# Residual-mix accumulation group reordered in the TensorE stream, with retimed warm-up matmuls, in a recurrent post-layernorm block kernel

A Trainium2 kernel in raw Bass, reviewed for correctness before it was run.

## The reference

~~~python
import numpy as np
import jax
import jax.numpy as jnp
def _softmax(x, axis=-1):
    return jax.nn.softmax(x, axis=axis)
def _gelu(x):
    return jax.nn.gelu(x, approximate=True)
def _silu(x):
    return jax.nn.silu(x)
def _sigmoid(x):
    return jax.nn.sigmoid(x)
def _layernorm(x, axis=-1, eps=1e-05):
    m = jnp.mean(x, axis=axis, keepdims=True)
    v = jnp.var(x, axis=axis, keepdims=True)
    return (x - m) / jnp.sqrt(v + eps)
def _scatter_add(tgt, idx, src, axis=0):
    return tgt.at[idx].add(src)
def _segment_sum(src, seg, n):
    return jax.ops.segment_sum(src, seg, n)
kernel_name = 'mk_seq_postln_d1_jaxref_r8_d81b5e'
def setup_inputs(seed: int=0):
    np.random.seed(seed)
    _w = jnp.asarray
    def _L0_attn_setup():
        import jax, jax.numpy as jnp
        import numpy as np
        D_MODEL = 128
        D_STATE = 128
        BATCH = 8
        SEQ = 512
        key = jax.random.key(seed)
        ks = jax.random.split(key, 10)
        s = 0.1
        return {'x': jax.random.normal(ks[0], (BATCH, SEQ, D_MODEL), dtype=jnp.float32), 'Wi': jax.random.normal(ks[1], (D_STATE, D_MODEL), dtype=jnp.float32) * 0.02, 'bi': jnp.zeros((D_STATE,), dtype=jnp.float32), 'Ws': jax.random.normal(ks[2], (D_STATE, D_MODEL), dtype=jnp.float32) * 0.02, 'bs': jnp.zeros((D_STATE,), dtype=jnp.float32), 'Wo': jax.random.normal(ks[3], (D_MODEL, D_STATE), dtype=jnp.float32) * 0.02, 'bo': jnp.zeros((D_MODEL,), dtype=jnp.float32), 'A': jax.random.normal(ks[4], (D_STATE, D_STATE), dtype=jnp.float32) * s, 'B': jax.random.normal(ks[5], (D_STATE, D_STATE), dtype=jnp.float32) * s, 'C': jax.random.normal(ks[6], (D_STATE, D_STATE), dtype=jnp.float32) * s}
    _L0_attn_in = _L0_attn_setup()
    def _L0_ffn_setup():
        import jax, jax.numpy as jnp
        import numpy as np
        DIM = 128
        HIDDEN = 384
        SCALE = 1.0 / 127.0
        def _dequant(w_int, dtype):
            return w_int.astype(dtype) * jnp.asarray(SCALE, dtype)
        key = jax.random.key(seed)
        k_x, k_g, k_u, k_d = jax.random.split(key, 4)
        x = jax.random.normal(k_x, (4, 256, DIM), dtype=jnp.float32)
        w_gate = jax.random.randint(k_g, (HIDDEN, DIM), -127, 128, dtype=jnp.int32)
        w_up = jax.random.randint(k_u, (HIDDEN, DIM), -127, 128, dtype=jnp.int32)
        w_down = jax.random.randint(k_d, (DIM, HIDDEN), -127, 128, dtype=jnp.int32)
        return {'x': x, 'w_gate': w_gate, 'w_up': w_up, 'w_down': w_down}
    _L0_ffn_in = _L0_ffn_setup()
    _d = {'L0_attn_x': _L0_attn_in['x'], 'L0_attn_Wi': _L0_attn_in['Wi'], 'L0_attn_bi': _L0_attn_in['bi'], 'L0_attn_Ws': _L0_attn_in['Ws'], 'L0_attn_bs': _L0_attn_in['bs'], 'L0_attn_Wo': _L0_attn_in['Wo'], 'L0_attn_bo': _L0_attn_in['bo'], 'L0_attn_A': _L0_attn_in['A'], 'L0_attn_B': _L0_attn_in['B'], 'L0_attn_C': _L0_attn_in['C'], 'L0_ffn_w_gate': _L0_ffn_in['w_gate'], 'L0_ffn_w_up': _L0_ffn_in['w_up'], 'L0_ffn_w_down': _L0_ffn_in['w_down']}
    _x0 = _d['L0_attn_x']
    _d['L0_attn_x'] = jax.random.normal(jax.random.fold_in(jax.random.key(seed), 1), (8, 512, 128), dtype=_x0.dtype)
    del _x0
    return _d
def reference(L0_attn_x, L0_attn_Wi, L0_attn_bi, L0_attn_Ws, L0_attn_bs, L0_attn_Wo, L0_attn_bo, L0_attn_A, L0_attn_B, L0_attn_C, L0_ffn_w_gate, L0_ffn_w_up, L0_ffn_w_down):
    def _L0_attn_ref(x, Wi, bi, Ws, bs, Wo, bo, A, B, C):
        import jax, jax.numpy as jnp
        import numpy as np
        D_MODEL = 128
        D_STATE = 128
        BATCH = 8
        SEQ = 512
        u = jnp.einsum('bsd,nd->bsn', x, Wi) + bi
        sp = jnp.einsum('bsd,nd->bsn', x, Ws) + bs
        def step(state, inp):
            u_t, sp_t = inp
            state = jnp.tanh(state @ A.T + u_t @ B.T) + sp_t
            y_t = state @ C.T
            return (state, y_t)
        state0 = jnp.zeros((x.shape[0], A.shape[0]), dtype=x.dtype)
        _, ys = jax.lax.scan(step, state0, (u.transpose(1, 0, 2), sp.transpose(1, 0, 2)))
        ys = ys.transpose(1, 0, 2)
        out = jnp.einsum('bsn,dn->bsd', ys, Wo) + bo
        return out
    def _L0_ffn_ref(x, w_gate, w_up, w_down):
        import jax, jax.numpy as jnp
        import numpy as np
        DIM = 128
        HIDDEN = 384
        SCALE = 1.0 / 127.0
        def _dequant(w_int, dtype):
            return w_int.astype(dtype) * jnp.asarray(SCALE, dtype)
        wg = _dequant(w_gate, x.dtype)
        wu = _dequant(w_up, x.dtype)
        wd = _dequant(w_down, x.dtype)
        gate = jnp.einsum('bsd,hd->bsh', x, wg)
        up = jnp.einsum('bsd,hd->bsh', x, wu)
        h = jax.nn.silu(gate) * up
        return jnp.einsum('bsh,dh->bsd', h, wd)
    x = L0_attn_x
    x = _layernorm(x + _L0_attn_ref(x, L0_attn_Wi, L0_attn_bi, L0_attn_Ws, L0_attn_bs, L0_attn_Wo, L0_attn_bo, L0_attn_A, L0_attn_B, L0_attn_C), axis=-1)
    x = _layernorm(x + _L0_ffn_ref(x, L0_ffn_w_gate, L0_ffn_w_up, L0_ffn_w_down), axis=-1)
    return x
_drawn_inputs = setup_inputs
def setup_inputs(seed=0):
    import zlib
    import numpy as np
    out = dict(_drawn_inputs(seed))
    spreads = {'L0_attn_bi': (0.0, 0.1), 'L0_attn_bs': (0.0, 0.1), 'L0_attn_bo': (0.0, 0.1)}
    factors = {}
    for name, (base, spread) in spreads.items():
        noise = np.random.default_rng([zlib.crc32(name.encode()), seed]).standard_normal(out[name].shape)
        drawn = base * np.exp(spread * noise) if base else spread * noise
        out[name] = jnp.asarray(drawn.astype(out[name].dtype))
    for name, factor in factors.items():
        out[name] = (out[name] * factor).astype(out[name].dtype)
    return out
~~~

## The kernel before

This version passed the check below.

~~~python
import concourse.bass as bass
from concourse import mybir
from contextlib import ExitStack
BATCH, SEQ, D, HIDDEN = 8, 512, 128, 384
STEPS = 16
BLK = STEPS * BATCH
NBLK = SEQ // STEPS
HT = HIDDEN // D
EPS = 1e-5
SCALE = 1.0 / 127.0
RSQRT_MAGIC = 0x5F3759DF - 0x40000000 - 0x00400000
NEWTON = 3
X_CHUNKS = [(0, 2 * BLK), (2 * BLK, SEQ * BATCH)]
TAIL_WARM = 8
WARM = 448
def post_ln_recurrent_block(nc, x_t, w_chain, w_out, bo_row, w_gate_up, w_down, out):
    fp32, int32 = mybir.dt.float32, mybir.dt.int32
    ALU = mybir.AluOpType
    TANH = mybir.ActivationFunctionType.Tanh
    ctx = ExitStack()
    with ctx:
        def sb(name, shape, dt=fp32):
            return ctx.enter_context(nc.sbuf_tensor(name, shape, dt))
        def bank(name):
            return ctx.enter_context(nc.psum_tensor(name, [128, 512], fp32))
        def sem(name):
            return ctx.enter_context(nc.semaphore(name))
        x_sb = sb("x_sb", [D, SEQ * BATCH])
        wc = sb("wc", [D, 4 * D + 2])
        A_T, B_T, Wi, Ws = (wc[:, i * D:(i + 1) * D] for i in range(4))
        bs_col, bi_col = wc[:, 4 * D:4 * D + 1], wc[:, 4 * D + 1:4 * D + 2]
        wo = sb("wo", [D, 2 * D])
        C, Wo_T = wo[:, 0:D], wo[:, D:2 * D]
        bo_sb = sb("bo_sb", [1, D])
        wgu_int = sb("wgu_int", [D, 2 * HIDDEN], int32)
        wd_int = sb("wd_int", [D, HT * D], int32)
        wgu = sb("wgu", [D, 2 * HIDDEN])
        wd = sb("wd", [D, HT * D])
        prev_x_T = sb("prev_x_T", [D, 2 * D])
        AWs_T, BWi_T = prev_x_T[:, 0:D], prev_x_T[:, D:2 * D]
        WoC_T = sb("WoC_T", [D, D])
        mix_x_T = sb("mix_x_T", [D, D])
        bias_rows = sb("bias_rows", [1, 3 * D])
        Abs_row, Bbi_row, z_bias = (bias_rows[0:1, i * D:(i + 1) * D] for i in range(3))
        out_bias = sb("out_bias", [1, D])
        warm = sb("warm", [128, 512], mybir.dt.bfloat16)
        ones = sb("ones", [128, BLK])
        ident = sb("ident", [128, 128])
        x_blk = sb("x_blk", [D, 2, BLK])
        h = sb("h", [D, 2, BLK])
        x1 = sb("x1", [BLK, 2, D])
        x1_T = sb("x1_T", [D, BLK])
        th = sb("th", [D, HT, BLK])
        gt = sb("gt", [D, HT, BLK])
        hid = sb("hid", [D, HT, BLK])
        y = sb("y", [BLK, 2, D])
        stats = sb("stats", [BLK, 2, 6])
        mv = sb("mv", [BLK, 2, 2])
        rs = sb("rs", [BLK, 2, 3])
        pre = [bank("pre_even"), bank("pre_odd")]
        mix_ps, x1T_ps, gate_ps, up_ps, down_ps = (
            bank(n) for n in ("mix_ps", "x1T_ps", "gate_ps", "up_ps", "down_ps"))
        warm_ps = bank("warm_ps")
        last_gate = [pre[0], pre[1], gate_ps]
        last_up = [up_ps, x1T_ps, mix_ps]
        wc_loaded, wo_loaded, ffn_loaded = sem("wc_loaded"), sem("wo_loaded"), sem("ffn_loaded")
        x_loaded = [sem(f"x_loaded{i}") for i in range(len(X_CHUNKS))]
        warm_ready = sem("warm_ready")
        consts_ready = sem("consts_ready")
        products = sem("products")
        folded = sem("folded")
        weights_ready = sem("weights_ready")
        x_blk_ready = sem("x_blk_ready")
        x_blk_used = sem("x_blk_used")
        z_ready = sem("z_ready")
        h_ready = sem("h_ready")
        mix_ready = sem("mix_ready")
        x1_ready = sem("x1_ready")
        x1T_ready, x1T_copied = sem("x1T_ready"), sem("x1T_copied")
        gate_ready, up_ready = sem("gate_ready"), sem("up_ready")
        th_ready = sem("th_ready")
        hid_ready = sem("hid_ready")
        down_ready = sem("down_ready")
        y_ready = sem("y_ready")
        y_stored = [sem("y_stored_even"), sem("y_stored_odd")]
        dve_step = sem("dve_step")
        LAST = NBLK - 1
        block = ctx.enter_context(nc.Block())
        @block.sync
        def _(sp):
            sp.dma_start(wc[:], w_chain[:, :]).then_inc(wc_loaded, 16)
            sp.dma_start(wo[:], w_out[:, :]).then_inc(wo_loaded, 16)
            sp.dma_start(bo_sb[:], bo_row[:, :]).then_inc(wo_loaded, 16)
            a, b = X_CHUNKS[1]
            sp.dma_start(x_sb[:, a:b], x_t[:, a:b]).then_inc(x_loaded[1], 16)
            def store(k, parity):
                sp.wait_ge(y_ready, k + 1)
                sp.dma_start(out[bass.ds(k * BLK, BLK), :], y[:, parity, :]).then_inc(y_stored[parity], 16)
            with nc.sync.Fori(0, NBLK // 2) as j:
                store(j * 2, 0)
                store(j * 2 + 1, 1)
            for parity in range(2):
                sp.wait_ge(y_stored[parity], 16 * (NBLK // 2))
        @block.gpsimd
        def _(pool):
            nc.gpsimd.memset(ones[:], 1.0).then_inc(consts_ready, 1)
            pool.wait_ge(consts_ready, 1)
            nc.gpsimd.affine_select(out=ident[:], in_=ones[:], compare_op=ALU.is_equal, fill=0.0,
                                    base=0, pattern=[[-1, 128]],
                                    channel_multiplier=1).then_inc(consts_ready, 1)
            def copy_x(k, parity, first=False):
                if not first:
                    pool.wait_ge(x_blk_used, k - 1)
                nc.gpsimd.tensor_copy(x_blk[:, parity, :],
                                      x_sb[:, bass.ds(k * BLK, BLK)]).then_inc(x_blk_ready, 1)
            pool.wait_ge(x_loaded[0], 16)
            copy_x(0, 0, first=True)
            copy_x(1, 1, first=True)
            pool.wait_ge(x_loaded[1], 16)
            with nc.gpsimd.Fori(1, NBLK // 2) as j:
                copy_x(j * 2, 0)
                copy_x(j * 2 + 1, 1)
        @block.scalar
        def _(act):
            a, b = X_CHUNKS[0]
            act.dma_start(x_sb[:, a:b], x_t[:, a:b]).then_inc(x_loaded[0], 16)
            act.dma_start(wgu_int[:], w_gate_up[:, :]).then_inc(ffn_loaded, 16)
            act.dma_start(wd_int[:], w_down[:, :]).then_inc(ffn_loaded, 16)
            def chain_tanh(k, i, parity):
                act.wait_ge(z_ready, k * STEPS + i + 1)
                nc.scalar.activation(h[:, parity, i * BATCH:(i + 1) * BATCH],
                                     pre[parity][:, i * BATCH:(i + 1) * BATCH],
                                     TANH).then_inc(h_ready, 1)
            def gate_tanh(k, j, gate_ps=gate_ps, tile=0):
                act.wait_ge(gate_ready, k + 1 + tile)
                nc.scalar.activation(th[:, j, :], gate_ps[:, j * BLK:(j + 1) * BLK], TANH,
                                     scale=0.5).then_inc(th_ready, 1)
            def period(k, parity, ffn=True):
                for i in range(STEPS):
                    chain_tanh(k, i, parity)
                    if ffn and 12 <= i < 12 + HT:
                        gate_tanh(k - 1, i - 12)
            period(0, 0, ffn=False)
            period(1, 1)
            with nc.scalar.Fori(1, NBLK // 2 - 1) as j:
                period(j * 2, 0)
                period(j * 2 + 1, 1)
            period(LAST - 1, 0)
            period(LAST, 1)
            for j in range(HT):
                gate_tanh(LAST, j, gate_ps=last_gate[j], tile=j)
        @block.tensor
        def _(pe):
            mm = nc.tensor.matmul
            def chain_step(k, i, parity):
                at = i * BATCH
                rhs = h[:, parity, at - BATCH:at] if i else h[:, 1 - parity, BLK - BATCH:BLK]
                pe.wait_ge(h_ready, k * STEPS + i)
                mm(pre[parity][:, at:at + BATCH], A_T, rhs, start=False, stop=True,
                   skip_group_check=True).then_inc(z_ready, 1)
            def pre_x(k, parity):
                mm(pre[parity][:, 0:BLK], BWi_T, x_sb[:, bass.ds(k * BLK, BLK)],
                   start=True, stop=False, skip_group_check=True)
            def pre_prev_x(k, parity):
                mm(pre[parity][:, 0:BLK], AWs_T, x_sb[:, bass.ds(k * BLK - BATCH, BLK)],
                   start=False, stop=False, skip_group_check=True)
            def pre_bias(parity):
                mm(pre[parity][:, 0:BLK], z_bias, ones[0:1, :], start=False, stop=True,
                   skip_group_check=True)
            def keep_warm(columns):
                mm(warm_ps[:, 0:columns], warm[:, 0:128], warm[:, 0:columns], start=True, stop=True)
            def mix_x(k, parity, first=False):
                if not first:
                    pe.wait_ge(x1_ready, k)
                pe.wait_ge(x_blk_ready, k + 1)
                mm(mix_ps[:, 0:D], x_blk[:, parity, :], mix_x_T[:], start=True,
                   stop=False).then_inc(x_blk_used, 1)
                mm(mix_ps[:, 0:D], ones[0:1, :], out_bias[:], start=False, stop=False)
            def mix_h(parity):
                mm(mix_ps[:, 0:D], h[:, parity, :], WoC_T[:], start=False,
                   stop=True).then_inc(mix_ready, 1)
            def transpose_x1(k, parity):
                pe.wait_ge(x1_ready, k + 1)
                nc.tensor.transpose(x1T_ps[:, 0:BLK], x1[:, parity, :],
                                    ident[:]).then_inc(x1T_ready, 1)
            def gate(k, j, gate_ps=gate_ps, each=False):
                pe.wait_ge(x1T_copied, k + 1)
                last = mm(gate_ps[:, j * BLK:(j + 1) * BLK], wgu[:, j * D:(j + 1) * D], x1_T[:],
                          start=True, stop=True)
                if each or j == HT - 1:
                    last.then_inc(gate_ready, 1)
            def up(j, up_ps=up_ps, each=False):
                last = mm(up_ps[:, j * BLK:(j + 1) * BLK], wgu[:, HIDDEN + j * D:HIDDEN + (j + 1) * D],
                          x1_T[:], start=True, stop=True)
                if each or j == HT - 1:
                    last.then_inc(up_ready, 1)
            def residual(k, first=False):
                if not first:
                    pe.wait_ge(y_ready, k)
                mm(down_ps[:, 0:D], x1_T[:], ident[:], start=True, stop=False)
            def down(k, j, tile=0):
                pe.wait_ge(hid_ready, k + 1 + tile)
                last = mm(down_ps[:, 0:D], hid[:, j, :], wd[:, j * D:(j + 1) * D],
                          start=False, stop=(j == HT - 1))
                if j == HT - 1:
                    last.then_inc(down_ready, 1)
            def period(k, parity, ffn_down=2, nxt=True):
                for i in range(STEPS):
                    chain_step(k, i, parity)
                    if i == 7:
                        keep_warm(512)
                        keep_warm(128)
                    elif i == 15:
                        keep_warm(WARM - 64)
                    else:
                        keep_warm(WARM)
                    if i == 0:
                        mix_h(1 - parity)
                    if i == 1 and nxt:
                        pre_x(k + 1, 1 - parity)
                    if i == 2 and nxt:
                        pre_prev_x(k + 1, 1 - parity)
                    if i == 3 and nxt:
                        pre_bias(1 - parity)
                    if i == 4 and ffn_down:
                        residual(k - 2, first=(ffn_down == 1))
                    if 5 <= i < 5 + HT and ffn_down:
                        down(k - 2, i - 5)
                    if i == 8:
                        transpose_x1(k - 1, 1 - parity)
                    if 9 <= i < 9 + HT:
                        gate(k - 1, i - 9)
                    if 12 <= i < 12 + HT:
                        up(i - 12)
                    if i == STEPS - 1:
                        mix_x(k, parity)
            pe.wait_ge(warm_ready, 1)
            for _ in range(6):
                keep_warm(512)
            pe.wait_ge(wc_loaded, 16)
            mm(gate_ps[:, 0:D], Wi, B_T, start=True, stop=True)
            mm(gate_ps[:, D:2 * D], Ws, A_T, start=True, stop=True).then_inc(products, 1)
            mm(mix_ps[0:1, 0:D], bs_col, A_T, start=True, stop=True)
            mm(mix_ps[0:1, D:2 * D], bi_col, B_T, start=True, stop=True).then_inc(products, 1)
            keep_warm(512)
            pe.wait_ge(folded, 1)
            pe.wait_ge(x_loaded[0], 16)
            mm(pre[0][:, 0:BLK], BWi_T, x_sb[:, 0:BLK], start=True, stop=False, skip_group_check=True)
            mm(pre[0][:, BATCH:BLK], AWs_T, x_sb[:, 0:BLK - BATCH], start=False, stop=False,
               skip_group_check=True)
            pe.wait_ge(folded, 2)
            pe.wait_ge(consts_ready, 2)
            mm(pre[0][:, BATCH:BLK], Abs_row, ones[0:1, 0:BLK - BATCH], start=False, stop=False,
               skip_group_check=True)
            mm(pre[0][:, 0:BLK], Bbi_row, ones[0:1, :], start=False, stop=True,
               skip_group_check=True).then_inc(z_ready, 1)
            for i in range(1, STEPS):
                chain_step(0, i, 0)
                keep_warm(WARM if i in (1, 5, 9, 11, 15) else 512)
                if i == 1:
                    pre_x(1, 1)
                if i == 2:
                    pre_prev_x(1, 1)
                if i == 3:
                    pe.wait_ge(folded, 3)
                    pre_bias(1)
                if i == 5:
                    pe.wait_ge(wo_loaded, 32)
                    mm(gate_ps[:, 0:D], C, Wo_T, start=True, stop=True).then_inc(products, 1)
                if i == 9:
                    pe.wait_ge(folded, 4)
                    mm(up_ps[:, 0:D], Ws, WoC_T[:], start=True, stop=True).then_inc(products, 1)
                if i == 11:
                    mm(down_ps[0:1, 0:D], bs_col, WoC_T[:], start=True, stop=False)
                    mm(down_ps[0:1, 0:D], ones[0:1, 0:1], bo_sb[:], start=False,
                       stop=True).then_inc(products, 1)
            pe.wait_ge(folded, 6)
            mix_x(0, 0, first=True)
            pe.wait_ge(x_loaded[1], 16)
            pe.wait_ge(weights_ready, 2)
            period(1, 1, ffn_down=0)
            period(2, 0, ffn_down=1)
            period(3, 1)
            with nc.tensor.Fori(2, NBLK // 2 - 1) as j:
                period(j * 2, 0)
                period(j * 2 + 1, 1)
            period(LAST - 1, 0)
            period(LAST, 1, nxt=False)
            pe.wait_ge(h_ready, SEQ)
            mix_h(1)
            keep_warm(512)
            residual(LAST - 1)
            for j in range(HT):
                down(LAST - 1, j)
            for _ in range(TAIL_WARM):
                keep_warm(512)
            transpose_x1(LAST, 1)
            keep_warm(512)
            keep_warm(512)
            for j in range(HT):
                gate(LAST, j, gate_ps=last_gate[j], each=True)
            for j in range(HT):
                up(j, up_ps=last_up[j], each=True)
            keep_warm(512)
            residual(LAST)
            for j in range(HT):
                down(LAST, j, tile=j)
        @block.vector
        def _(dve):
            class Counter:
                at = 0
            def signal(ins):
                Counter.at = Counter.at + 1
                ins.then_inc(dve_step, 1)
                return Counter.at
            def scratch(n):
                return mv[:, n, 0:1], mv[:, n, 1:2], rs[:, n, 0:1], rs[:, n, 1:2], rs[:, n, 2:3]
            def ln_stats(v, n):
                return signal(nc.vector.bn_stats(stats[:, n, :], v))
            def ln_moments(n, before):
                dve.wait_ge(dve_step, before)
                nc.vector.nop(nofuse=True)
                return signal(nc.vector.bn_aggr(mv[:, n, :], stats[:, n, :]))
            def ln_half(n, before):
                mean, var, nh, r, t = scratch(n)
                dve.wait_ge(dve_step, before)
                return signal(nc.vector.tensor_scalar(nh, var, EPS, -0.5, ALU.add, ALU.mult))
            def ln_guess(n, before):
                mean, var, nh, r, t = scratch(n)
                dve.wait_ge(dve_step, before)
                return signal(nc.vector.tensor_scalar(r.bitcast(int32), nh.bitcast(int32), -0.5,
                                                      float(RSQRT_MAGIC), ALU.mult, ALU.add))
            def ln_square(n, before):
                mean, var, nh, r, t = scratch(n)
                dve.wait_ge(dve_step, before)
                return signal(nc.vector.scalar_tensor_tensor(out=t, in0=r, scalar=nh, in1=r,
                                                             op0=ALU.mult, op1=ALU.mult))
            def ln_improve(n, before):
                mean, var, nh, r, t = scratch(n)
                dve.wait_ge(dve_step, before)
                return signal(nc.vector.scalar_tensor_tensor(out=r, in0=t, scalar=1.5, in1=r,
                                                             op0=ALU.add, op1=ALU.mult))
            def ln_out(dst, v, n, before, done):
                mean, var, nh, r, t = scratch(n)
                dve.wait_ge(dve_step, before)
                nc.vector.tensor_scalar(dst, v, mean, r, ALU.subtract, ALU.mult).then_inc(done, 1)
            def ln_root(n, at):
                at = ln_guess(n, ln_half(n, ln_moments(n, at)))
                for _ in range(NEWTON):
                    at = ln_improve(n, ln_square(n, at))
                return at
            LN_OPS = 4 + 2 * NEWTON
            def norm1(k, parity):
                dve.wait_ge(mix_ready, k + 1)
                v = mix_ps[:, 0:D]
                ln_out(x1[:, parity, :], v, 0, ln_root(0, ln_stats(v, 0)), x1_ready)
            def copy_x1T(k):
                dve.wait_ge(x1T_ready, k + 1)
                nc.vector.tensor_copy(x1_T[:], x1T_ps[:, 0:BLK]).then_inc(x1T_copied, 1)
            def tiles(ps):
                return ps[:, 0:HT * BLK].rearrange("p (j n) -> p j n", j=HT)
            def hidden(k):
                dve.wait_ge(th_ready, HT * (k + 1))
                gated = signal(nc.vector.scalar_tensor_tensor(
                    out=gt[:], in0=th[:], scalar=1.0, in1=tiles(gate_ps), op0=ALU.add, op1=ALU.mult))
                dve.wait_ge(dve_step, gated)
                dve.wait_ge(up_ready, k + 1)
                nc.vector.tensor_tensor(hid[:], gt[:], tiles(up_ps), ALU.mult).then_inc(hid_ready, 1)
            def last_gated(j):
                dve.wait_ge(th_ready, HT * LAST + j + 1)
                return signal(nc.vector.scalar_tensor_tensor(
                    out=gt[:, j, :], in0=th[:, j, :], scalar=1.0,
                    in1=last_gate[j][:, j * BLK:(j + 1) * BLK], op0=ALU.add, op1=ALU.mult))
            def last_hidden(j, gated):
                dve.wait_ge(dve_step, gated)
                dve.wait_ge(up_ready, LAST + 1 + j)
                nc.vector.tensor_tensor(hid[:, j, :], gt[:, j, :],
                                        last_up[j][:, j * BLK:(j + 1) * BLK],
                                        ALU.mult).then_inc(hid_ready, 1)
            def norm2(k, parity, stored=None):
                dve.wait_ge(down_ready, k + 1)
                v = down_ps[:, 0:D]
                root = ln_root(1, ln_stats(v, 1))
                if stored is not None:
                    dve.wait_ge(y_stored[parity], stored * 16)
                ln_out(y[:, parity, :], v, 1, root, y_ready)
            nc.vector.memset(warm[:], 0.0).then_inc(warm_ready, 1)
            dve.wait_ge(products, 1)
            nc.vector.tensor_copy(prev_x_T[:, D:2 * D], gate_ps[:, 0:D])
            nc.vector.tensor_copy(prev_x_T[:, 0:D], gate_ps[:, D:2 * D]).then_inc(folded, 1)
            dve.wait_ge(products, 2)
            nc.vector.tensor_copy(bias_rows[0:1, 0:2 * D], mix_ps[0:1, 0:2 * D]).then_inc(folded, 1)
            dve.wait_ge(folded, 2)
            nc.vector.tensor_tensor(z_bias, Abs_row, Bbi_row, ALU.add).then_inc(folded, 1)
            dve.wait_ge(products, 3)
            nc.vector.tensor_copy(WoC_T[:], gate_ps[:, 0:D]).then_inc(folded, 1)
            dve.wait_ge(consts_ready, 2)
            dve.wait_ge(products, 4)
            nc.vector.tensor_tensor(mix_x_T[:], ident[:], up_ps[:, 0:D], ALU.add).then_inc(folded, 1)
            dve.wait_ge(products, 5)
            nc.vector.tensor_copy(out_bias[:], down_ps[0:1, 0:D]).then_inc(folded, 1)
            dve.wait_ge(ffn_loaded, 32)
            nc.vector.tensor_scalar(wgu[:], wgu_int[:], SCALE, None, ALU.mult).then_inc(weights_ready, 1)
            nc.vector.tensor_scalar(wd[:], wd_int[:], SCALE, 0.5, ALU.mult, ALU.mult).then_inc(weights_ready, 1)
            norm1(0, 0)
            copy_x1T(0)
            hidden(0)
            norm1(1, 1)
            copy_x1T(1)
            norm2(0, 0)
            hidden(1)
            norm1(2, 0)
            copy_x1T(2)
            norm2(1, 1)
            hidden(2)
            ahead = Counter.at
            per_period = 2 * LN_OPS + 1
            def period(k, parity, stored):
                norm1(k - 1, 1 - parity)
                copy_x1T(k - 1)
                norm2(k - 2, parity, stored)
                hidden(k - 1)
            with nc.vector.Fori(2, NBLK // 2) as j:
                Counter.at = (j - 2) * (2 * per_period) + ahead
                period(j * 2, 0, j - 1)
                period(j * 2 + 1, 1, j - 1)
            Counter.at = ahead + (NBLK - 4) * per_period
            norm1(LAST, 1)
            copy_x1T(LAST)
            norm2(LAST - 1, 0, NBLK // 2 - 1)
            gated = [last_gated(0), last_gated(1)]
            last_hidden(0, gated[0])
            gated += [last_gated(2)]
            last_hidden(1, gated[1])
            last_hidden(2, gated[2])
            norm2(LAST, 1, NBLK // 2 - 1)
def kernel(L0_attn_x, L0_attn_Wi, L0_attn_bi, L0_attn_Ws, L0_attn_bs, L0_attn_Wo, L0_attn_bo,
           L0_attn_A, L0_attn_B, L0_attn_C, L0_ffn_w_gate, L0_ffn_w_up, L0_ffn_w_down):
    import numpy as np
    import concourse.bacc as bacc
    from concourse.bass_utils import run_bass_kernel_spmd
    cat = np.concatenate
    arrays = {
        "x_t": np.ascontiguousarray(np.transpose(L0_attn_x, (2, 1, 0))).reshape(D, SEQ * BATCH),
        "w_chain": cat([np.transpose(L0_attn_A), np.transpose(L0_attn_B), L0_attn_Wi, L0_attn_Ws,
                        np.reshape(L0_attn_bs, (D, 1)), np.reshape(L0_attn_bi, (D, 1))], axis=1),
        "w_out": cat([L0_attn_C, np.transpose(L0_attn_Wo)], axis=1),
        "bo_row": np.reshape(L0_attn_bo, (1, D)),
        "w_gate_up": cat([np.transpose(L0_ffn_w_gate), np.transpose(L0_ffn_w_up)], axis=1),
        "w_down": np.transpose(np.reshape(np.transpose(L0_ffn_w_down), (HT, D, D)), (1, 0, 2)).reshape(D, HT * D),
    }
    arrays = {n: np.ascontiguousarray(a) for n, a in arrays.items()}
    nc = bacc.Bacc("TRN2", target_bir_lowering=False, num_devices=1)
    ins = [nc.dram_tensor(n, a.shape, mybir.dt.from_np(a.dtype), kind="ExternalInput").ap()
           for n, a in arrays.items()]
    out = nc.dram_tensor("out", (SEQ * BATCH, D), mybir.dt.float32, kind="ExternalOutput").ap()
    post_ln_recurrent_block(nc, *ins, out)
    r = run_bass_kernel_spmd(nc, [arrays], core_ids=[0])
    rows = r.results[0]["out"]
    return np.ascontiguousarray(np.transpose(np.reshape(rows, (SEQ, BATCH, D)), (1, 0, 2)))
~~~

## The change

The residual mix for a block of 16 steps is the sum of an output-bias row, the input block and the projected state, accumulated in one PSUM bank. The change issues the bias matmul early, right behind the transpose of the previous block's normalised rows, so it opens the accumulation group. The input matmul at the end of the period then only adds to it. That shortens the PE work at the period boundary, where the recurrent chain is waiting, and the filler matmuls that keep the array clock up are resized to match.

~~~diff
--- before.py
+++ after.py
@@ -168,15 +168,14 @@
                 mm(pre[parity][:, 0:BLK], z_bias, ones[0:1, :], start=False, stop=True,
                    skip_group_check=True)
             def keep_warm(columns):
                 mm(warm_ps[:, 0:columns], warm[:, 0:128], warm[:, 0:columns], start=True, stop=True)
-            def mix_x(k, parity, first=False):
-                if not first:
-                    pe.wait_ge(x1_ready, k)
+            def mix_bias():
+                mm(mix_ps[:, 0:D], ones[0:1, :], out_bias[:], start=True, stop=False)
+            def mix_x(k, parity):
                 pe.wait_ge(x_blk_ready, k + 1)
-                mm(mix_ps[:, 0:D], x_blk[:, parity, :], mix_x_T[:], start=True,
+                mm(mix_ps[:, 0:D], x_blk[:, parity, :], mix_x_T[:], start=False,
                    stop=False).then_inc(x_blk_used, 1)
-                mm(mix_ps[:, 0:D], ones[0:1, :], out_bias[:], start=False, stop=False)
             def mix_h(parity):
                 mm(mix_ps[:, 0:D], h[:, parity, :], WoC_T[:], start=False,
                    stop=True).then_inc(mix_ready, 1)
             def transpose_x1(k, parity):
@@ -206,15 +205,9 @@
                     last.then_inc(down_ready, 1)
             def period(k, parity, ffn_down=2, nxt=True):
                 for i in range(STEPS):
                     chain_step(k, i, parity)
-                    if i == 7:
-                        keep_warm(512)
-                        keep_warm(128)
-                    elif i == 15:
-                        keep_warm(WARM - 64)
-                    else:
-                        keep_warm(WARM)
+                    keep_warm(512 if i == 7 else WARM // 2 if i == 8 else WARM)
                     if i == 0:
                         mix_h(1 - parity)
                     if i == 1 and nxt:
                         pre_x(k + 1, 1 - parity)
@@ -227,8 +220,9 @@
                     if 5 <= i < 5 + HT and ffn_down:
                         down(k - 2, i - 5)
                     if i == 8:
                         transpose_x1(k - 1, 1 - parity)
+                        mix_bias()
                     if 9 <= i < 9 + HT:
                         gate(k - 1, i - 9)
                     if 12 <= i < 12 + HT:
                         up(i - 12)
@@ -255,9 +249,9 @@
             mm(pre[0][:, 0:BLK], Bbi_row, ones[0:1, :], start=False, stop=True,
                skip_group_check=True).then_inc(z_ready, 1)
             for i in range(1, STEPS):
                 chain_step(0, i, 0)
-                keep_warm(WARM if i in (1, 5, 9, 11, 15) else 512)
+                keep_warm(WARM // 2 if i in (11, 15) else WARM if i in (1, 2, 3, 5, 9) else 512)
                 if i == 1:
                     pre_x(1, 1)
                 if i == 2:
                     pre_prev_x(1, 1)
@@ -274,9 +268,10 @@
                     mm(down_ps[0:1, 0:D], bs_col, WoC_T[:], start=True, stop=False)
                     mm(down_ps[0:1, 0:D], ones[0:1, 0:1], bo_sb[:], start=False,
                        stop=True).then_inc(products, 1)
             pe.wait_ge(folded, 6)
-            mix_x(0, 0, first=True)
+            mix_bias()
+            mix_x(0, 0)
             pe.wait_ge(x_loaded[1], 16)
             pe.wait_ge(weights_ready, 2)
             period(1, 1, ffn_down=0)
             period(2, 0, ffn_down=1)
~~~

## The check

The check is the build for the chip, then a run in the instruction-level simulator with its race detector on. The run must end, and the outputs must be finite and agree with the reference within bounds. The ways it can end:

A. it passes
B. a data race: two accesses to the same memory (SBUF, PSUM or DRAM) that nothing orders, a PSUM bank conflict among them
C. a semaphore race: a wait that different increments can meet, or an increment or clear that is not ordered with a wait and can change what the wait sees
D. deadlock or hang: instructions wait on each other for ever, whether the build finds the cycle, the simulator stops, or the run times out
E. NaN or inf turns up in an output or on the way
F. wrong values: finite, but they differ from the reference by more than the check allows
G. a read of memory that was never written or still holds another tile's data, or an access out of bounds
H. the build refuses the kernel: no space, an operand or instruction that the hardware rules do not allow, or a check of the builder such as low-precision accumulation
I. the chip stops the program with an error

## The review, before the run

**Reuse of `mix_ps` (riskiest).** The old `mix_x` waited `pe.wait_ge(x1_ready, k)` before its `start=True` matmul overwrote the bank. That wait is gone, and the overwrite now happens at i == 8 in `mix_bias()`.

The last reader of block k-1 is `norm1(k-1)` on VectorE. It reads `mix_ps` in `bn_stats` and again in `ln_out`, and `ln_out` increments `x1_ready` on completion. `mix_bias()` stands directly after `transpose_x1(k - 1, 1 - parity)`, which executes `pe.wait_ge(x1_ready, k + 1)` with its own k equal to k-1. The threshold is therefore exactly k, as before. Both DVE reads have finished before PE writes the bank, so there is no race and no bank conflict.

**First block.** `mix_ps` row 0 held the folded bias rows. DVE copies them out before `folded` reaches 2, and PE waits `folded` ≥ 6 before `mix_bias()`. The same wait covers `out_bias` (sixth increment) and `mix_x_T` (fifth). `ones` is covered by the earlier `consts_ready` ≥ 2.

**Trip counts.** NBLK = 32.
- `mix_bias` runs once in the prologue and once in each period k = 1..31 (1, 2, 3, loop 4..29, 30, 31), which is 32 times.
- `mix_x` also runs 32 times.
- `mix_h` runs in 31 periods plus once in the tail, also 32 times.

Each group is opened, added to and closed in turn. In period k the order is `mix_h` of k-1 at i = 0, `mix_bias` at i = 8, `mix_x` at i = 15. No group is left open when the tail uses `mix_ps` as `last_up[2]`, and that use follows the `x1_ready` ≥ 32 wait of `transpose_x1(LAST, 1)`.

**Written bits.** `mix_bias` is a K = 1 matmul with `ones[0:1, :]` as [1, 128] and `out_bias` as [1, 128], so it writes all 128 partitions and columns 0:128. By the Trainium skill's "PSUM — Partial Sum Buffer", a starting matmul clears the bits of its bank and quadrants, overwrites its output and sets those bits. `mix_x` and `mix_h` with `start=False` then add over exactly the same region. No other matmul writes `mix_ps` between i = 8 and the next `mix_h`: gate, up, transpose, warm and chain use other banks.

**Open group across other groups.** The group now stays open for about eight steps. The earlier version already held this group open across the period edge and held `down_ps` open from i = 4 to 7 among filler matmuls. The check therefore accepts interleaving across banks.

**`x_blk` handshake.** `mix_x` still waits `x_blk_ready` ≥ k+1 and still increments `x_blk_used` once per block. Pool's `copy_x(k)` waits k-1, which `mix_x(k-2)` supplies. Counts are unchanged, and no cycle is added.

**Deadlock.** `mix_bias` adds no wait. The removed wait was already implied by an earlier one in the same PE stream. `transpose_x1(k-1)` depends on `norm1(k-1)`, fed by `mix_h` at i = 0 of the same period, which comes earlier.

**Filler matmuls.** Widths are 512, 448 and 224, all within one bank and within `warm`. They write only `warm_ps`, which nobody reads. Every real dependency between engines has a semaphore, so the retiming alters no ordering guarantee. The chain still gates each step on `h_ready`.

**Call sites.** The `first` parameter was dropped from `mix_x`, and the prologue call was updated to `mix_x(0, 0)`. The other call already passed two arguments. Both nested conditional expressions parse as intended.

**Numerics.** The fp32 sum takes the bias first instead of second, which is a rounding-level difference.

The place that deserves the least trust is the lost wait in `mix_x`. It is closed by the identical threshold in `transpose_x1`.

Chances: A 96%, B 1%, C 0.5%, D 0.5%, E 0.3%, F 0.9%, G 0.3%, H 0.4%, I 0.1%.

Forecast: A

## The result

The version passed the check.

## Which parts matter

Each of these was run through the same check:

- the change without its part at lines 210 to 216 (from `if i == 7:`) of the kernel before: passed the check

## Why

**The bank that lost its wait.** The old `mix_x` ran `pe.wait_ge(x1_ready, k)` before its starting matmul overwrote `mix_ps`. That overwrite now comes from `mix_bias()` at i == 8. In the code of `period`, `transpose_x1(k - 1, 1 - parity)` stands on the line above it and begins with `pe.wait_ge(x1_ready, k + 1)`. Called with k - 1, it waits for exactly k, the old threshold. `x1_ready` reaches k when `ln_out` of `norm1(k-1)` completes, and `ln_out` is the last VectorE read of `mix_ps` for that block. PE issues in order, so the overwrite follows both the statistics read and the output read.

The other waits PE passes by step 8 would not have covered this. `residual(k - 2, ...)` waits for `y_ready` at k-2, which `norm2(k-3)` supplies. `down(k - 2, i - 5)` waits for `hid_ready` at k-1, which `hidden(k-2)` supplies. On VectorE both come before `norm1(k-1)`. The chain's waits on `h_ready` follow ScalarE, whose stream by then has waited only on earlier PE matmuls, the gate matmuls among them up to block k-2. With `mix_bias()` one line higher, ahead of the transpose, PE could have written the bank while VectorE read it (not run).

**The accumulation group.** Exactly one matmul per block opens the group: `ones[0:1, :], out_bias[:], start=True, stop=False`. Its output is all 128 partitions and columns 0:128, the same region that `mix_x` and `mix_h` add to. In period k the order is `mix_h` of block k-1 at step 0, `mix_bias` at step 8 and `mix_x` at step 15. `mix_h` of block k follows at step 0 of the next period, or in the tail for the last block. Openers, adders and closers each number 32.

Had `mix_x` kept `start=True`, on a chip it would have cleared the written bits and overwritten the bias, giving finite wrong rows (not run). Had both been `start=False`, on a chip block k would have added onto the sum of block k-1 (not run).

**The prologue.** Partition 0 of `mix_ps` first holds the two folded bias rows. `pe.wait_ge(folded, 6)` stands before `mix_bias()`, so VectorE has copied those rows out and `mix_x_T` and `out_bias` are written. `mix_x(0, 0)` no longer opens the group, so leaving out this first `mix_bias()` would have lost block 0's bias and, on a chip, made `mix_x(0, 0)` add wherever a written bit was still set by an earlier kernel (not run).

**The tail.** `last_up[2]` reuses `mix_ps`. The PE stream passes `transpose_x1(LAST, 1)`, and with it `x1_ready` ≥ 32, before that `up` is issued. No further `mix_bias` is issued after the one in the last period, and `mix_h(1)` in the tail closes the group that one opened, so no group is open there.

**The fillers.** `keep_warm` reads the zeroed `warm` tile and writes `warm_ps`, which no instruction reads. The run without the part at lines 210 to 216 kept the old widths inside `period` and also passed. The reordering of the mix therefore does not rest on that retiming for correctness.

**Not settled.** No run isolates the move of `mix_bias` or the new widths in the prologue. No timing is shown, so whether the period boundary became shorter is unknown.

## On a chip

The pass does not show whether the resized fillers keep the PE array at its full clock, which the Trainium skill's "TensorE: Matmul & The Clock Gate" ties to recent activity in a free-running window; no timing or chip run is shown. The ordering on `mix_ps` rests on semaphore waits and the program order of the PE stream, and not on the filler widths.

## The review in hindsight

The forecast of A was right. The deciding step was to put numbers on the removed wait: `mix_x` waited for `x1_ready` at k, and the review showed that `transpose_x1(k - 1, 1 - parity)`, directly ahead of `mix_bias()`, waits for the same k. It then tied that value to the completion of `ln_out`, the last reader of the bank.

The second useful step was counting openers, adders and closers to 32 each and ordering them inside a period. That closed the danger of a `start=False` matmul with no opener.

The review judged the filler retiming harmless because `warm_ps` has no reader and each real dependency between engines has a semaphore. The run with the old widths in `period` agrees with that, though it tests only that part of the retiming.

There is one thin place. The review did not ask whether some other wait would also have protected the bank. Checking `y_ready`, `hid_ready` and `h_ready` shows that none does by step 8, so the wait in `transpose_x1` and its place ahead of `mix_bias` carry the whole guarantee.

## What to carry to other kernels

When a change moves the opening matmul of a PSUM accumulation group earlier, compute the values of the waits the issuing engine has passed at the new place, and compare them with the increment made by the bank's last reader. Then count one `start=True` matmul per group, prologue included, and check that its output covers every partition and column the later `start=False` matmuls add to, and that no other `start=True` matmul touches the same bank and quadrants while the group is open. Before a wait is removed, check that an earlier wait in the same in-order stream already covers what it proved, for example one that tests the same semaphore at no lower a threshold with nothing resetting the semaphore between; where nothing else gives that order, the order of those lines must be kept from then on.
